# A change to a kernel

A Trainium2 kernel in raw Bass. Each change is traced through the code before it is run; then its result is given, and at the end why.

## The inputs

From the reference program:

~~~python
kernel_name = 'mk_decoder_preln_d1_seqx_r4_b667c4'
~~~

The reference program's inputs, by name, type and shape:

~~~text
x: float32 [4, 512, 256]
ctx_1024: float32 [4, 1601, 256]
L0_attn_Wz_f: float32 [256, 256]
L0_attn_bz_f: float32 [256]
L0_attn_Wh_f: float32 [256, 256]
L0_attn_bh_f: float32 [256]
L0_attn_Wz_b: float32 [256, 256]
L0_attn_bz_b: float32 [256]
L0_attn_Wh_b: float32 [256, 256]
L0_attn_bh_b: float32 [256]
L0_attn_W_out: float32 [512, 256]
L0_attn_b_out: float32 [256]
L0_xattn_Wq: float32 [256, 256]
L0_xattn_Wk: float32 [256, 256]
L0_xattn_Wv: float32 [256, 256]
L0_ffn_Wq: float32 [256, 512]
L0_ffn_bq: float32 [512]
L0_ffn_bn_gamma: float32 [64]
L0_ffn_bn_beta: float32 [64]
L0_ffn_sub_key0: float32 [32, 32]
L0_ffn_sub_key1: float32 [32, 32]
L0_ffn_expert_down: float32 [256, 256]
L0_ffn_expert_up: float32 [256, 256]
~~~

## The kernel

This version passes the check below. Parts that the changes do not touch are left out, as marked.

~~~python
import concourse.bass as bass
from concourse import mybir
from contextlib import ExitStack
F32 = mybir.dt.float32
F32R = mybir.dt.float32r
ALU = mybir.AluOpType
ACT = mybir.ActivationFunctionType
AX = mybir.AxisListType
P = 128
BATCH, SEQ, D = 4, 512, 256
TOKENS = BATCH * SEQ
TPB = SEQ // P
TILES = TOKENS // P
DC = D // P
CTX = 1601
CT = -(-CTX // P)
# ... lines 17 to 22 left out
HEADS, QD = 8, 64
HALF = QD // 2
KEYS, TOPK, EXPERTS = 32, 4, 256
QC = HEADS * QD // P
ATT_SCALE = float(D) ** -0.5
# ... lines 28 to 30 left out
    def sb(self, name, shape, dt=F32):
        return self.ctx.enter_context(self.nc.sbuf_tensor(f"{self.name}_{name}", shape, dt))
    def ps(self, name, shape, dt=F32):
        return self.ctx.enter_context(self.nc.psum_tensor(f"{self.name}_{name}", shape, dt))
    def sem(self, name):
        return self.ctx.enter_context(self.nc.semaphore(f"{self.name}_{name}"))
# ... lines 37 to 56 left out
        last = pe.matmul(out, ll, rh, start=False, stop=(i == n - 1))
    return last
def rstd_tail(dve, link, ve, root, y, t, u, rstd):
    link(dve.reciprocal(y, root))
    link(dve.tensor_tensor(t, y, y, ALU.mult))
    link(dve.scalar_tensor_tensor(out=u, in0=t, scalar=-0.5, in1=ve, op0=ALU.mult, op1=ALU.mult))
    return dve.scalar_tensor_tensor(out=rstd, in0=u, scalar=1.5, in1=y, op0=ALU.add, op1=ALU.mult)
def stage_gru(nc, keep, d):
    x_all, ident, mv2 = keep["x"], keep["ident"], keep["mv2"]
    Mh, Ml, WvTh, WvTl = keep["Mh"], keep["Ml"], keep["WvTh"], keep["WvTl"]
    q0h, q0l = keep["qT0"]
    with ExitStack() as ctx:
        st = Stage(nc, ctx, "gru")
        LEFT = keep["moments_left"]
        ZB = 3
# ... lines 72 to 83 left out
        ve, root, y0, t0, u0, rstd = (st.sb(n, [P, TILES]) for n in ("ve", "root", "y0", "t0", "u0", "rstd"))
# ... lines 85 to 89 left out
        hT = st.sb("hT", [P, 2, 2 * DC, SEQ])
        pT = st.ps("pT", [P, DC, SEQ])
        pP = st.ps("pP", [P, 4, SEQ])
        pO = st.ps("pO", [P, 2, 2, D])
# ... lines 94 to 100 left out
        ve_ready, root_ready, nbias_ready = st.sem("ve_ready"), st.sem("root_ready"), st.sem("nbias_ready")
# ... lines 102 to 104 left out
        proj_mm, gates, relu_ready, g_ready, zg_ready, h_ready = (
            st.sem(n) for n in ("proj_mm", "gates", "relu_ready", "g_ready", "zg_ready", "h_ready"))
        ve2_ready, x0_mm, x0_high, x0_low, q0_mm, q0_high = (
            st.sem(n) for n in ("ve2_ready", "x0_mm", "x0_high", "x0_low", "q0_mm", "q0_high"))
        xb_ready, out_mm, x2_ready = st.sem("xb_ready"), st.sem("out_mm"), st.sem("x2_ready")
# ... lines 110 to 112 left out
        FIRST = 6
        UNITS = 2 * DC
# ... lines 115 to 117 left out
        with nc.Block() as block:
# ... lines 119 to 163 left out
            def _(act):
# ... lines 165 to 189 left out
                for b in range(BATCH):
                    for u in range(UNITS):
                        n, way, ch = b * UNITS + u, u // DC, u % DC
                        for i in pieces_at(n):
                            act.wait_ge(ld_piece[i % RAW], 16 * (i // RAW + 1))
                            _, raw, hi, _ = pieces[i]
# ... lines 196 to 225 left out
            def _(dve):
                chained = [0]
                def link(ins):
                    chained[0] += 1
                    ins.then_inc(dve_chain, 1)
                    dve.wait_ge(dve_chain, chained[0])
# ... lines 232 to 282 left out
                def scan(b, u):
# ... lines 284 to 288 left out
                    keepg, add = c[:, n % ZB], z[:, n % ZB]
                    if u >= DC:
                        keepg, add = c[:, n % ZB, ::-1], z[:, n % ZB, ::-1]
# ... lines 292 to 356 left out
            def _(pe):
# ... lines 358 to 373 left out
                def output(b, t):
                    if t == 0:
                        pe.wait_ge(h_ready, UNITS * (b + 1))
                        if b >= 1:
                            pe.wait_ge(x2_ready, b)
                    for k in range(2 * DC):
                        last = pe.matmul(pO[:, t // 2, t % 2], hT[:, b % 2, k, t * P:(t + 1) * P], wout[:, k],
                                         start=(k == 0), stop=(k == 2 * DC - 1))
                    last.then_inc(out_mm, 1)
                def last_output(b):
                    def add(k, t):
# ... lines 385 to 441 left out
def stage_attention(nc, keep, d):
    x_all, ident, mv2, mv3 = keep["x"], keep["ident"], keep["mv2"], keep["mv3"]
# ... lines 444 to 446 left out
    KB = -(-CPAD // SEQ)
    RING = 3
    GROUPS = [range(i, min(i + 4, CT)) for i in range(0, CT, 4)]
# ... lines 450 to 479 left out
    with ExitStack() as ctx:
        st = Stage(nc, ctx, "att")
        ve, root, y0, t0, u0, rstd = (st.sb(n, [P, TILES]) for n in ("ve", "root", "y0", "t0", "u0", "rstd"))
# ... lines 483 to 495 left out
        pS = st.ps("pS", [P, KB * SEQ])
        pA = st.ps("pA", [P, SEQ])
        pR = st.ps("pR", [P, RING, SEQ])
        dve_chain, root_ready, ve_ready, xn_ready = (st.sem(n) for n in ("dve_chain", "root_ready", "ve_ready", "xn_ready"))
# ... lines 500 to 502 left out
        score_mm, max_ready, exp_ready, rinv_ready = (st.sem(n) for n in ("score_mm", "max_ready", "exp_ready", "rinv_ready"))
# ... lines 504 to 520 left out
        def half(it, which, n):
# ... lines 522 to 543 left out
        with nc.Block() as block:
            @block.sync
            def _(sp):
# ... lines 547 to 551 left out
            def _(pool):
                for m in (cTh[1], cTl[1]):
                    pool.memset(m[:, :, CTX:CPAD].bitcast(F32), 0.0).then_inc(pad_set, 1)
                for g in range(TILES):
                    for i in pieces_at(g):
                        pool.wait_ge(piece_hi, i + 1)
                        wait_context(pool, i)
                        _, raw, hi, lo = pieces[i]
                        pool.tensor_tensor(lo, raw(i % RAW), hi.bitcast(F32), ALU.subtract).then_inc(piece_lo, 1)
            @block.scalar
            def _(act):
# ... lines 563 to 577 left out
                def piece_high(i):
                    act.wait_ge(ld_piece[i % RAW], 16 * (i // RAW + 1))
                    wait_context(act, i)
                    _, raw, hi, _ = pieces[i]
                    act.activation(hi, raw(i % RAW), ACT.Copy).then_inc(piece_hi, 1)
                for g in range(TILES + 2):
                    if 0 <= g - 2 < TILES:
                        values(g - 2)
                    left = list(pieces_at(g)) if g < TILES else []
                    for it in SLOTS[g]:
                        if it[0] == "E":
# ... lines 589 to 592 left out
                            act.activation(prob[:, g % 2], pS[:, 0:CTX], ACT.Exp, bias=nmax[:, g % 2:g % 2 + 1],
                                           scale=ATT_SCALE, accum_out=rowsum[:, g % 2:g % 2 + 1]).then_inc(exp_ready, 1)
# ... lines 595 to 604 left out
            def _(dve):
                chained = [0]
                def note(ins):
                    ins.then_inc(dve_chain, 1)
                    chained[0] += 1
                    return chained[0]
                def link(ins):
                    dve.wait_ge(dve_chain, note(ins))
# ... lines 613 to 630 left out
                def output(g):
                    n = place[("O", g, 0)]
                    dve.wait_ge(bank_full, n + 1)
                    dve.tensor_tensor(x_all[:, g], pR[:, n % RING, 0:D], x_all[:, g], ALU.add).then_inc(bank_free, 1)
# ... lines 635 to 638 left out
                def row_max(g):
                    h = g % 2
                    for j in range(KB):
                        for it in lows(g, j):
                            low(it)
                        dve.wait_ge(score_mm, KB * g + j + 1)
# ... lines 645 to 650 left out
                    dve.tensor_scalar(nmax[:, h:h + 1], tmax[:, h:h + 1], -ATT_SCALE, None, ALU.mult).then_inc(max_ready, 1)
                left = range(keep["moments_left"] * TPB, TILES)
# ... lines 653 to 658 left out
                dve.tensor_scalar(ve[:, TPB:], mv2[:, TPB:, 1], LN_EPS, None, ALU.add).then_inc(ve_ready, 1)
                for g in range(TILES + 2):
# ... lines 661 to 675 left out
                    if g == 0:
                        dve.wait_ge(root_ready, 1)
# ... lines 678 to 680 left out
                    if g == TPB + 1:
                        dve.wait_ge(x3_ready, TPB)
                        dve.tensor_scalar(ve[:, 0:TPB], mv3[:, 0:TPB, 1], LN_EPS, None, ALU.add).then_inc(ve_ready, 1)
                    if g == TILES - 1:
                        dve.wait_ge(root_ready, 2)
# ... lines 686 to 688 left out
            def _(pe):
                def scores(g):
                    b, t = g // TPB, g % TPB
                    if b >= 1:
                        pe.wait_ge(bank_free, place[("Q", b, DC - 1)] + 1)
                    if b >= 1 and t == 0:
                        pe.wait_ge(piece_lo, PIECES * b)
                        pe.wait_ge(pad_set, 2)
                    if g >= 1:
                        pe.wait_ge(exp_ready, g)
                    for j in range(KB):
                        for it in between_scores(g, j):
                            item(it)
                        a, e = j * SEQ, min((j + 1) * SEQ, CPAD)
                        split_products(pe, pS[:, a:e], [
                            (tuple(q[:, k, t * P:(t + 1) * P] for q in qT[b % 2]),
                             (cTh[b % 2][:, k, a:e], cTl[b % 2][:, k, a:e])) for k in range(DC)]).then_inc(score_mm, 1)
                def item(it):
# ... lines 707 to 728 left out
                    elif kind == "Q":
                        pe.wait_ge(bank_free, place[("X", a, DC - 1)] + 1)
# ... lines 731 to 748 left out
                for g in range(TILES + 2):
                    if g < TILES:
                        scores(g)
                    for it in SLOTS[g]:
                        if it[0] not in "ES" and it not in early(g):
                            item(it)
def stage_ffn(nc, keep, d):
    x_all, ident, mv3 = keep["x"], keep["ident"], keep["mv3"]
    wqh, wql = keep["wqh"], keep["wql"]
# ... lines 758 to 766 stand in the diff
    QS = BATCH * QC
    ES = BATCH * DC
    with ExitStack() as ctx:
        st = Stage(nc, ctx, "ffn")
        down = st.sb("down", [P, DC, D])
        dnh, dnl = (st.sb(n, [P, DC, D], F32R) for n in ("dnh", "dnl"))
        up = st.sb("up", [P, DC, D])
        bq = st.sb("bq", [P, QC])
# ... lines 775 to 811 stand in the diff
        pK = pN = st.ps("pK", [P, SEQ])
        pB = st.ps("pB", [P, SEQ])
        def query_bank(n):
            return pO[:, n % 4] if n % 4 < 2 else pS[:, n % 4 - 2]
        def expert_bank(m):
            return pO[:, m % 4] if m % 4 < 2 else pT[:, m % 4 - 2]
        ld_down, ld_small, ld_key, ld_up = st.sem("ld_down"), st.sem("ld_small"), st.sem("ld_key"), st.sem("ld_up")
        zeroed, pair_ready, const_ready, dve_chain = (st.sem(n) for n in ("zeroed", "pair_ready", "const_ready", "dve_chain"))
        ve_ready, root_ready, down_high, down_low = (st.sem(n) for n in ("ve_ready", "root_ready", "down_high", "down_low"))
        keyn_ready, key_mm, key_ready = st.sem("keyn_ready"), st.sem("key_mm"), st.sem("key_ready")
        xn_ready, xT_mm, xTh_ready, xTl_ready = (st.sem(n) for n in ("xn_ready", "xT_mm", "xTh_ready", "xTl_ready"))
# ... lines 823 to 844 stand in the diff
            elif n < FIRST_ACT:
                eng.wait_ge(q_ready_pool, QC * (n - FIRST_POOL) + chunks)
            else:
                eng.wait_ge(q_ready_act, QC * (n - FIRST_ACT) + chunks)
# ... lines 849 to 857 stand in the diff
                sp.dma_start(bq[:], d["fbq"]).then_inc(ld_small, 16)
                sp.dma_start(affine[:], d["bn"]).then_inc(ld_small, 16)
                sp.dma_start(down[:], d["downT"].rearrange("(k p) n -> p k n", p=P)).then_inc(ld_down, 16)
# ... lines 861 to 868 stand in the diff
                    sp.wait_ge(y_ready, i + 1)
                    sp.dma_start(o[i], x_all[:, i]).then_inc(stored, 16)
                sp.wait_ge(stored, 16 * TILES)
# ... lines 872 to 902 stand in the diff
                    if i < LASTS:
                        outer(pool, i, 0, HEADS // 2).then_inc(prod_ready, 1)
                        pool.wait_ge(prod_ready, i + 1)
                        last = prod[:, i % PB, 0, EXPERTS - 1:EXPERTS]
# ... lines 907 to 919 stand in the diff
                        last = act.activation(xTs[b][0][:, k], pT[:, k], ACT.Copy)
                    last.then_inc(xTh_ready, 1)
                act.wait_ge(ld_small, 32)
                for b in range(BATCH):
                    for j in range(QC):
                        n = b * QC + j
                        act.wait_ge(query_mm, n + 1)
                        act.activation(qT[:, j, b * SEQ:(b + 1) * SEQ], query_bank(n), ACT.Identity,
                                       bias=bq[:, j:j + 1]).then_inc(query_read, 1)
# ... lines 929 to 940 stand in the diff
                        act.activation(q, q, ACT.Identity, scale=bn[:, 0:1], bias=bn[:, 1:2])\
                            .then_inc(q_ready_act, 1)
                def squared(n):
                    if n >= 1:
                        act.wait_ge(norm_mm, n)
                    for c in range(QC):
# ... lines 947 to 994 stand in the diff
                chained = [0]
                def note(ins):
                    ins.then_inc(dve_chain, 1)
                    chained[0] += 1
                    return chained[0]
                def need(count):
                    dve.wait_ge(dve_chain, count)
                def link(ins):
                    need(note(ins))
# ... lines 1004 to 1011 left out
                def low(b):
                    dve.wait_ge(xTh_ready, b)
                    for k in range(DC):
                        last = dve.tensor_tensor(xTs[b][1][:, k], pT[:, k], xTs[b][0][:, k].bitcast(F32), ALU.subtract)
# ... lines 1016 to 1022 stand in the diff
                link(dve.tensor_reduce(ku[:], keysq[:], AX.X, ALU.add))
                dve.tensor_scalar(k2[:], ku[:], NORM_EPS ** 2, None, ALU.max).then_inc(ve_ready, 1)
                for b in range(BATCH):
                    for j in range(QC):
                        n = b * QC + j
                        dve.wait_ge(query_read, n + 1)
                        last = dve.bn_stats(stats[:, n], qT[:, j, b * SEQ:(b + 1) * SEQ])
                        if j == 1 and b + 1 < BATCH:
                            low(b + 1)
# ... lines 1032 to 1040 stand in the diff
                    if b == 1:
                        dve.wait_ge(key_mm, 1)
                        dve.tensor_copy(keyT[:], pK[:, 0:P]).then_inc(key_ready, 1)
                link(last)
                dve.bn_aggr(mv[:], stats[:]).then_inc(mv_ready, 1)
                dve.wait_ge(avg_mm, 1)
                dve.tensor_scalar(avg[:, 1:2], pB[:, 1:2], BN_EPS, None, ALU.add)
# ... lines 1048 to 1056 stand in the diff
                def normed(n):
                    for c in range(QC):
                        q = qT[:, c, n * COLS:(n + 1) * COLS]
# ... lines 1060 to 1147 stand in the diff
                    dve.wait_ge(weight_mm, i - PB + 1)
                    a = note(outer(dve, i, 0, 1))
# ... lines 1150 to 1204 stand in the diff
                    pe.wait_ge(xn_ready, b)
                    if b >= 2:
# ... lines 1207 to 1212 left out
                def expert_product(m):
                    b, c = m // DC, m % DC
                    if m < 2:
                        pe.wait_ge(query_read, QS - 3 + m)
                    elif m < 4:
                        pe.wait_ge(xTl_ready, BATCH - 1)
                    else:
                        pe.wait_ge(gelu_ready, m - 3)
                    split_products(pe, expert_bank(m), [
                        ((dnh[:, k, c * P:(c + 1) * P], dnl[:, k, c * P:(c + 1) * P]), (xTs[b][0][:, k], xTs[b][1][:, k]))
                        for k in range(DC)]).then_inc(expert_mm, 1)
                def norms(n):
                    pe.wait_ge(sq_ready, n + 1)
                    if n >= 1:
                        pe.wait_ge(n2_ready, n)
                    for t in range(PER):
                        for c in range(QC):
                            a = t * HALVES + 4 * c
                            last = pe.matmul(pN[:, a:a + 4], sq[:, c, t * P:(t + 1) * P], group_of[:], start=True, stop=True)
                    last.then_inc(norm_mm, 1)
                def scores(i):
                    wait_query(pe, i // PER, QC)
                    if i >= 2:
                        pe.wait_ge(s_ready, i - 1)
                    for c in range(QC):
                        last = pe.matmul(pS[:, i % 2, c * P:(c + 1) * P], qT[:, c, i * P:(i + 1) * P], keyT[:],
                                         start=True, stop=True)
                    last.then_inc(score_mm, 1)
                def sum_heads(i):
# ... lines 1242 to 1262 stand in the diff
                        pe.wait_ge(xTl_ready, b)
                    for j in range(QC):
# ... lines 1265 to 1272 left out
                    if b == 1:
                        pe.wait_ge(keyn_ready, 1)
                        pe.transpose(pK[:, 0:P], keyn[:], ident[:]).then_inc(key_mm, 1)
# ... lines 1276 to 1280 left out
                for m in range(1, 3):
                    expert_product(m)
# ... lines 1283 to 1316 stand in the diff
        keep = {"x": st.sb("x", [P, TILES, D]), "ident": st.sb("ident", [P, P]), "mv2": st.sb("mv2", [P, TILES, 2]),
                "mv3": st.sb("mv3", [P, TILES, 2]), "moments_left": BATCH - 2}
        for n in ("Mh", "Ml", "WvTh", "WvTl"):
            keep[n] = st.sb(n, [P, DC, D], F32R)
# ... lines 1321 to 1363 left out
~~~

## The check

Each version is built for the chip and then run in the instruction-level simulator with its race detector on. The run must end, and the outputs must be finite and agree with the reference within bounds. A version can fail by a data race, a semaphore race, a deadlock, NaN or inf, wrong values, a read of memory that it has not written, or a refusal by the build. The simulator fills memory that was never written with NaN and refuses most reads of bytes that still belong to an earlier tile.

## Change 1, to the kernel above

~~~diff
--- before.py
+++ after.py
@@ -758,9 +758,11 @@
     PER = 2
     GROUPS = TILES // PER
     HALVES = 2 * HEADS
-    ROW = KEYS + TOPK
-    ABOVE = 8.0
+    PAD = TOPK
+    ROW = KEYS + PAD
+    ABOVE = 3.0e38
     FIRSTS = EXPERTS // KEYS
+    NEAR = KEYS + FIRSTS
     COLS = PER * P
     WEIGH, SUM = 5, 3
     PB = 3
@@ -775,37 +777,35 @@
         affine = st.sb("affine", [P, 2])
         key = st.sb("key", [P, P])
         keysq, keyn, keyT = st.sb("keysq", [P, P]), st.sb("keyn", [P, P]), st.sb("keyT", [P, P])
-        k2, kroot, ky, kt, ku, kinv = (st.sb(n, [P, 1]) for n in ("k2", "kroot", "ky", "kt", "ku", "kinv"))
+        k2, ku, kinv = (st.sb(n, [P, 1]) for n in ("k2", "ku", "kinv"))
         pair = st.sb("pair", [P, P])
         group_of = st.sb("group_of", [P, 4])
-        ve, root, y0, t0, u0, rstd = (st.sb(n, [P, TILES]) for n in ("ve", "root", "y0", "t0", "u0", "rstd"))
+        mhalf = st.sb("mhalf", [P, 1])
+        ve, rstd = (st.sb(n, [P, TILES]) for n in ("ve", "rstd"))
         xn = st.sb("xn", [P, 2, TPB, D])
         xTs = [keep["xT0"]] + [[st.sb(f"xT{b}{n}", [P, DC, SEQ], F32R) for n in "hl"] for b in range(1, BATCH)]
         qT = st.sb("qT", [P, QC, TOKENS])
         gT = st.sb("gT", [P, DC, TOKENS])
         stats = st.sb("stats", [P, QS, 6])
         mv, avg = st.sb("mv", [P, 2]), st.sb("avg", [P, 2])
-        nmean, diff, bve, broot, by, bt, bu, brstd = (
-            st.sb(n, [P, 1]) for n in ("nmean", "diff", "bve", "broot", "by", "bt", "bu", "brstd"))
+        nmean, diff, bve, brstd = (st.sb(n, [P, 1]) for n in ("nmean", "diff", "bve", "brstd"))
         bn = st.sb("bn", [P, 2])
         sq = st.sb("sq", [P, QC, COLS])
-        n2, nroot, ny, nt, nu, ninv = (st.sb(n, [P, 2, PER * HALVES]) for n in ("n2", "nroot", "ny", "nt", "nu", "ninv"))
-        s = st.sb("s", [P, 2, PER, HALVES, ROW])
-        picked = st.sb("picked", [P, PER, HALVES, ROW])
+        n2, ninv = (st.sb(n, [P, 2, PER * HALVES]) for n in ("n2", "ninv"))
+        s = st.sb("s", [P, 2, PER, HEADS, 2 * ROW])
+        picked = st.sb("picked", [P, PER, HEADS, 2 * ROW])
         top = st.sb("top", [P, 2, PER, HALVES, 2 * TOPK])
-        e = st.sb("e", [P, 2, PER, HALVES, KEYS])
-        etop = st.sb("etop", [P, 2, PER, HALVES, TOPK])
-        total = st.sb("total", [P, PER, HEADS, 2])
-        inv = st.sb("inv", [P, PER, HEADS, 2])
-        both = st.sb("both", [P, PER * HEADS])
-        raw1 = st.sb("raw1", [P, PER * HEADS, FIRSTS])
-        sum1, rest, restn = (st.sb(n, [P, PER, HEADS]) for n in ("sum1", "rest", "restn"))
+        ttop = st.sb("ttop", [P, 2, PER * HALVES, TOPK])
+        e = st.sb("e", [P, 2, PER, HEADS, NEAR])
+        total = st.sb("total", [P, PER * HEADS, 2])
+        inv = st.sb("inv", [P, PER * HEADS, 2])
+        near = st.sb("near", [P, 2, PER * HEADS, NEAR])
+        share = st.sb("share", [P, PER * HEADS, FIRSTS])
+        own = st.sb("own", [P, PER])
         first = st.sb("first", [P, 2, PER, HEADS, FIRSTS])
-        second = st.sb("second", [P, 2, PER, HEADS, KEYS])
         clamped = st.sb("clamped", [P, 2, PER])
         prod = st.sb("prod", [P, PB, HEADS, EXPERTS])
         hT = st.sb("hT", [P, 2, DC, P])
-        y = st.sb("y", [P, 2, D])
         pT = pW = st.ps("pT", [P, DC, SEQ])
         pO = st.ps("pO", [P, 2, SEQ])
         pS = st.ps("pS", [P, 2, SEQ])
@@ -823,22 +823,18 @@
         query_mm, query_read, expert_mm, gelu_ready = (
             st.sem(n) for n in ("query_mm", "query_read", "expert_mm", "gelu_ready"))
         mv_ready, avg_mm, bn_ready = st.sem("mv_ready"), st.sem("avg_mm"), st.sem("bn_ready")
-        sq_ready, norm_mm, n2_ready, nroot_ready = (
-            st.sem(n) for n in ("sq_ready", "norm_mm", "n2_ready", "nroot_ready"))
+        sq_ready, norm_mm, n2_ready, ninv_ready = (
+            st.sem(n) for n in ("sq_ready", "norm_mm", "n2_ready", "ninv_ready"))
         q_ready_dve, q_ready_pool, q_ready_act = (st.sem(n) for n in ("q_ready_dve", "q_ready_pool", "q_ready_act"))
-        score_mm, s_ready, top_ready, e_ready, etop_ready = (
-            st.sem(n) for n in ("score_mm", "s_ready", "top_ready", "e_ready", "etop_ready"))
-        weights_ready, prod_ready, prod_done, part_ready, weight_mm, h_ready, out_mm = (
-            st.sem(n) for n in ("weights_ready", "prod_ready", "prod_done", "part_ready", "weight_mm", "h_ready", "out_mm"))
-        out_read, y_ready, stored = st.sem("out_read"), st.sem("y_ready"), st.sem("stored")
-        ADD = WEIGH + 2
-        POOL_ADDS = TILES - WEIGH
+        score_mm, s_ready, scaled, top_ready, e_ready, ttop_ready, etop_ready, picked_ready = (
+            st.sem(n) for n in ("score_mm", "s_ready", "scaled", "top_ready", "e_ready", "ttop_ready", "etop_ready",
+                                "picked_ready"))
+        weights_ready, prod_ready, prod_done, weight_mm, h_ready, out_mm = (
+            st.sem(n) for n in ("weights_ready", "prod_ready", "prod_done", "weight_mm", "h_ready", "out_mm"))
+        y_ready, stored = st.sem("y_ready"), st.sem("stored")
         FIRST_POOL, FIRST_ACT = 2, 4
-        LEFT = TILES - WEIGH + 1
         LASTS = TILES - PER
         SHARE = 5
-        FOLDED = (4, 2)
-        FOLD_AT = (12, 13)
         def wait_query(eng, n, chunks):
             if n < FIRST_POOL:
                 eng.wait_ge(q_ready_dve, QC * n + chunks)
@@ -849,9 +845,10 @@
         def outer(eng, i, a, b):
             n, t = i // PER, i % PER
             shape = [P, b - a, FIRSTS, KEYS]
+            second = near[:, n % 2, t * HEADS + a:t * HEADS + b, 0:KEYS]
             return eng.tensor_tensor(prod[:, i % PB, a:b].rearrange("p h (i j) -> p h i j", j=KEYS),
                                      first[:, n % 2, t, a:b].unsqueeze(3).broadcast_to(shape),
-                                     second[:, n % 2, t, a:b].unsqueeze(2).broadcast_to(shape), ALU.mult)
+                                     second.unsqueeze(2).broadcast_to(shape), ALU.mult)
         with nc.Block() as block:
             @block.sync
             def _(sp):
@@ -861,8 +858,8 @@
                 sp.wait_ge(zeroed, 1)
                 for h in range(2):
                     for half in range(2):
-                        q = (2 * h + half) * HALF
-                        sp.dma_start(key[q:q + HALF, q:q + HALF], d["keys"][half]).then_inc(ld_key, 16)
+                        r, q = (2 * h + 1 - half) * HALF, (2 * h + half) * HALF
+                        sp.dma_start(key[r:r + HALF, q:q + HALF], d["keys"][half]).then_inc(ld_key, 16)
                 sp.dma_start(up[:], d["up"].rearrange("(c p) n -> p c n", p=P)).then_inc(ld_up, 16)
                 o = d["out"].rearrange("b (t p) d -> (b t) p d", p=P)
                 for i in range(TILES):
@@ -872,31 +869,51 @@
             @block.gpsimd
             def _(pool):
                 pool.memset(key[:], 0.0).then_inc(zeroed, 1)
+                pool.memset(mhalf[:], -0.5).then_inc(const_ready, 1)
+                def inverse_root(out, value):
+                    return pool.tensor_tensor(out, value, mhalf[:].broadcast_to([P, out.shape[1]]), ALU.pow)
+                pool.wait_ge(const_ready, 1)
+                pool.wait_ge(ve_ready, 1)
+                inverse_root(rstd[:, TPB:], ve[:, TPB:]).then_inc(root_ready, 1)
                 pool.memset(pair[:], 0.0).then_inc(pair_ready, 1)
                 pool.memset(group_of[:], 0.0).then_inc(const_ready, 1)
                 for n, off in enumerate((0, QD, -QD)):
                     pool.wait_ge(pair_ready, n + 1)
                     pool.affine_select(out=pair[:], in_=pair[:], compare_op=ALU.not_equal, fill=0.5, base=off,
                                        pattern=[[-1, P]], channel_multiplier=1).then_inc(pair_ready, 1)
-                pool.wait_ge(const_ready, 1)
+                pool.wait_ge(ve_ready, 2)
+                inverse_root(kinv[:], k2[:]).then_inc(root_ready, 1)
+                pool.wait_ge(root_ready, 2)
+                pool.wait_ge(const_ready, 2)
                 pool.wait_ge(pair_ready, 4)
                 for q in range(4):
-                    pool.memset(group_of[q * HALF:(q + 1) * HALF, q:q + 1], 1.0).then_inc(const_ready, 1)
-                pool.wait_ge(const_ready, 5)
-                pool.memset(s[:, :, :, :, KEYS:ROW], ABOVE).then_inc(const_ready, 1)
+                    pool.memset(group_of[q * HALF:(q + 1) * HALF, q ^ 1:(q ^ 1) + 1], 1.0).then_inc(const_ready, 1)
+                pool.wait_ge(const_ready, 6)
+                pool.memset(s[:, :, :, :, 0:PAD], ABOVE).then_inc(const_ready, 1)
+                pool.memset(s[:, :, :, :, 2 * ROW - PAD:], ABOVE).then_inc(const_ready, 1)
+                pool.wait_ge(ve_ready, 3)
+                inverse_root(brstd[:], bve[:]).then_inc(root_ready, 1)
                 pool.wait_ge(bn_ready, 1)
                 for n in range(FIRST_POOL, FIRST_ACT):
                     for c in range(QC):
                         q = qT[:, c, n * COLS:(n + 1) * COLS]
                         pool.tensor_scalar(q, q, bn[:, 0:1], bn[:, 1:2], ALU.mult, ALU.add).then_inc(q_ready_pool, 1)
-                def add_output(i):
-                    pool.wait_ge(out_read, i + 1)
-                    pool.tensor_tensor(x_all[:, i], y[:, i % 2], x_all[:, i], ALU.add).then_inc(y_ready, 1)
-                for i in range(TILES):
+                def inverse_norms(n):
+                    pool.wait_ge(n2_ready, n + 1)
+                    inverse_root(ninv[:, n % 2], n2[:, n % 2]).then_inc(ninv_ready, 1)
+                def scale(i):
                     n, t = i // PER, i % PER
-                    if t == 0:
-                        for j in range(max(i - ADD, 0), i - ADD + PER):
-                            add_output(j)
+                    pool.wait_ge(s_ready, i + 1)
+                    pool.wait_ge(ninv_ready, n + 1)
+                    if n >= 2:
+                        pool.wait_ge(weights_ready, n - 1)
+                    by = ninv[:, n % 2, t * HALVES:(t + 1) * HALVES].rearrange("p (h s) -> p h s", s=2)
+                    pool.tensor_tensor(e[:, n % 2, t, :, 0:KEYS], s[:, n % 2, t, :, PAD:ROW],
+                                       by[:, :, 0:1].broadcast_to([P, HEADS, KEYS]), ALU.mult)
+                    pool.tensor_tensor(e[:, n % 2, t, :, KEYS:NEAR], s[:, n % 2, t, :, ROW:ROW + FIRSTS],
+                                       by[:, :, 1:2].broadcast_to([P, HEADS, FIRSTS]), ALU.mult).then_inc(scaled, 1)
+                def products(i):
+                    n, t = i // PER, i % PER
                     pool.wait_ge(weights_ready, n + 1)
                     if i >= PB:
                         pool.wait_ge(weight_mm, i - PB + 1)
@@ -907,13 +924,20 @@
                         pool.tensor_tensor(last, last, clamped[:, n % 2, t:t + 1], ALU.add).then_inc(prod_done, 1)
                         outer(pool, i, HEADS // 2, HEADS).then_inc(prod_done, 1)
                     else:
-                        outer(pool, i, SHARE, HEADS).then_inc(part_ready, 1)
-                for i in range(TILES - ADD, POOL_ADDS):
-                    add_output(i)
+                        outer(pool, i, SHARE, HEADS).then_inc(prod_done, 1)
+                inverse_norms(0)
+                scale(0)
+                scale(1)
+                inverse_norms(1)
+                for n in range(GROUPS):
+                    for t in range(PER):
+                        if n + 1 < GROUPS:
+                            scale(PER * (n + 1) + t)
+                        products(PER * n + t)
+                    if n + 2 < GROUPS:
+                        inverse_norms(n + 2)
             @block.scalar
             def _(act):
-                act.wait_ge(ve_ready, 1)
-                act.activation(root[:, TPB:], ve[:, TPB:], ACT.Sqrt).then_inc(root_ready, 1)
                 def high(b):
                     act.wait_ge(xT_mm, b)
                     for k in range(DC):
@@ -929,12 +953,8 @@
                         if j == 1 and b + 1 < BATCH:
                             high(b + 1)
                     if b == 0:
-                        act.wait_ge(ve_ready, 2)
-                        act.activation(kroot[:], k2[:], ACT.Sqrt).then_inc(root_ready, 1)
                         act.wait_ge(ld_down, 16)
                         act.activation(dnh[:], down[:], ACT.Copy).then_inc(down_high, 1)
-                act.wait_ge(ve_ready, 3)
-                act.activation(broot[:], bve[:], ACT.Sqrt).then_inc(root_ready, 1)
                 def normed(n):
                     for c in range(QC):
                         q = qT[:, c, n * COLS:(n + 1) * COLS]
@@ -947,48 +967,51 @@
                         wait_query(act, n, c + 1)
                         last = act.activation(sq[:, c], qT[:, c, n * COLS:(n + 1) * COLS], ACT.Square)
                     last.then_inc(sq_ready, 1)
-                def norm_root(n):
-                    act.wait_ge(n2_ready, n + 1)
-                    act.activation(nroot[:, n % 2], n2[:, n % 2], ACT.Sqrt).then_inc(nroot_ready, 1)
+                def gelu(m):
+                    b, c = m // DC, m % DC
+                    act.wait_ge(expert_mm, m + 1)
+                    act.activation(gT[:, c, b * SEQ:(b + 1) * SEQ], expert_bank(m), ACT.Gelu).then_inc(gelu_ready, 1)
+                def take_scores(i):
+                    act.wait_ge(score_mm, i + 1)
+                    if i >= 2 * PER:
+                        act.wait_ge(picked_ready, i - 2 * PER + 1)
+                        act.wait_ge(scaled, i - 2 * PER + 1)
+                    act.activation(s[:, (i // PER) % 2, i % PER, :, PAD:2 * ROW - PAD],
+                                   pS[:, i % 2].rearrange("p (h k) -> p h k", k=2 * KEYS), ACT.Copy).then_inc(s_ready, 1)
                 def exponentials(i):
                     n, t = i // PER, i % PER
-                    act.wait_ge(s_ready, i + 1)
-                    if n >= 2:
-                        act.wait_ge(weights_ready, n - 1)
-                    act.activation(e[:, n % 2, t], s[:, n % 2, t, :, 0:KEYS], ACT.Exp).then_inc(e_ready, 1)
+                    act.wait_ge(scaled, i + 1)
+                    act.activation(e[:, n % 2, t], e[:, n % 2, t], ACT.Exp).then_inc(e_ready, 1)
+                def top_exponentials(n):
+                    act.wait_ge(ttop_ready, n + 1)
+                    act.activation(ttop[:, n % 2], ttop[:, n % 2], ACT.Exp).then_inc(etop_ready, 1)
                 def read_output(i):
                     act.wait_ge(out_mm, i + 1)
-                    if i >= 2:
-                        act.wait_ge(y_ready, i - 1)
-                    act.activation(y[:, i % 2], pO[:, i % 2, 0:D], ACT.Copy).then_inc(out_read, 1)
-                for n in range(2):
-                    squared(n)
-                    norm_root(n)
+                    act.activation(x_all[:, i], pO[:, i % 2, 0:D], ACT.Copy).then_inc(y_ready, 1)
+                for m in range(3):
+                    gelu(m)
+                take_scores(0)
+                take_scores(1)
+                squared(0)
+                squared(1)
+                for m in range(3, ES):
+                    gelu(m)
                 squared(2)
                 for n in range(GROUPS):
-                    if n >= 1 and n + 1 < GROUPS:
-                        if n + 1 >= FIRST_ACT:
-                            normed(n + 1)
-                        if n + 1 > 2:
-                            squared(n + 1)
                     for t in range(PER):
                         i = PER * n + t
+                        if 2 <= i + 1 < TILES:
+                            take_scores(i + 1)
                         exponentials(i)
-                        if t == 0 and i - WEIGH - 1 >= 0:
+                        if t == PER - 1:
+                            top_exponentials(n)
+                        if i - WEIGH - 1 >= 0:
                             read_output(i - WEIGH - 1)
-                    act.wait_ge(top_ready, 2 * PER * (n + 1))
-                    act.activation(etop[:, n % 2], top[:, n % 2, :, :, TOPK:], ACT.Exp).then_inc(etop_ready, 1)
-                    if n >= 1 and n + 1 < GROUPS:
-                        norm_root(n + 1)
-                    if PER * n - WEIGH >= 0:
-                        read_output(PER * n - WEIGH)
-                    if n == 0:
-                        for m in range(ES):
-                            b, c = m // DC, m % DC
-                            act.wait_ge(expert_mm, m + 1)
-                            act.activation(gT[:, c, b * SEQ:(b + 1) * SEQ], expert_bank(m), ACT.Gelu)\
-                                .then_inc(gelu_ready, 1)
-                for i in range(TILES - WEIGH - 1, POOL_ADDS):
+                        if t == 0 and 3 <= n + 2 < GROUPS:
+                            if n + 2 >= FIRST_ACT:
+                                normed(n + 2)
+                            squared(n + 2)
+                for i in range(TILES - WEIGH - 1, TILES):
                     read_output(i)
             @block.vector
             def _(dve):
@@ -1016,7 +1039,6 @@
                     last.then_inc(xTl_ready, 1)
                 dve.tensor_scalar(ve[:, TPB:], mv3[:, TPB:, 1], LN_EPS, None, ALU.add).then_inc(ve_ready, 1)
                 dve.wait_ge(root_ready, 1)
-                link(rstd_tail(dve, link, ve[:, TPB:], root[:, TPB:], y0[:, TPB:], t0[:, TPB:], u0[:, TPB:], rstd[:, TPB:]))
                 normalise(1)
                 dve.wait_ge(ld_key, 64)
                 link(dve.tensor_tensor(keysq[:], key[:], key[:], ALU.mult))
@@ -1032,9 +1054,7 @@
                             if b + 2 < BATCH:
                                 normalise(b + 2)
                     if b == 0:
-                        dve.wait_ge(ve_ready, 2)
                         dve.wait_ge(root_ready, 2)
-                        link(rstd_tail(dve, link, k2[:], kroot[:], ky[:], kt[:], ku[:], kinv[:]))
                         dve.tensor_scalar(keyn[:], key[:], kinv[:], None, ALU.mult).then_inc(keyn_ready, 1)
                         dve.wait_ge(down_high, 1)
                         dve.tensor_tensor(dnl[:], down[:], dnh[:].bitcast(F32), ALU.subtract).then_inc(down_low, 1)
@@ -1048,9 +1068,7 @@
                 dve.tensor_scalar(nmean[:], pB[:, 0:1], -1.0, None, ALU.mult)
                 link(dve.tensor_tensor(diff[:], mv[:, 0:1], pB[:, 0:1], ALU.subtract))
                 dve.tensor_scalar(bve[:], diff[:], diff[:], avg[:, 1:2], ALU.mult, ALU.add).then_inc(ve_ready, 1)
-                dve.wait_ge(ve_ready, 3)
                 dve.wait_ge(root_ready, 3)
-                link(rstd_tail(dve, link, bve[:], broot[:], by[:], bt[:], bu[:], brstd[:]))
                 link(dve.tensor_tensor(bn[:, 0:1], affine[:, 0:1], brstd[:], ALU.mult))
                 dve.tensor_scalar(bn[:, 1:2], bn[:, 0:1], nmean[:], affine[:, 1:2], ALU.mult, ALU.add).then_inc(bn_ready, 1)
                 dve.wait_ge(bn_ready, 1)
@@ -1060,88 +1078,64 @@
                         dve.tensor_scalar(q, q, bn[:, 0:1], bn[:, 1:2], ALU.mult, ALU.add).then_inc(q_ready_dve, 1)
                 def squares(n):
                     dve.wait_ge(norm_mm, n + 1)
+                    if n >= 2:
+                        dve.wait_ge(ninv_ready, n - 1)
                     dve.tensor_scalar(n2[:, n % 2], pN[:, 0:PER * HALVES], NORM_EPS ** 2, None, ALU.max)\
                         .then_inc(n2_ready, 1)
-                def inverse_norm_steps(n):
-                    h = n % 2
-                    yy, t, u = ny[:, h], nt[:, h], nu[:, h]
-                    dve.wait_ge(nroot_ready, n + 1)
-                    a = note(dve.reciprocal(yy, nroot[:, h]))
-                    yield
-                    need(a)
-                    a = note(dve.tensor_tensor(t, yy, yy, ALU.mult))
-                    yield
-                    need(a)
-                    a = note(dve.scalar_tensor_tensor(out=u, in0=t, scalar=-0.5, in1=n2[:, h], op0=ALU.mult,
-                                                      op1=ALU.mult))
-                    yield
-                    need(a)
-                    norms_at.append(note(dve.scalar_tensor_tensor(out=ninv[:, h], in0=u, scalar=1.5, in1=yy,
-                                                                  op0=ALU.add, op1=ALU.mult)))
-                    yield
                 def top_scores(i):
                     n, t = i // PER, i % PER
                     h = n % 2
-                    dve.wait_ge(score_mm, i + 1)
-                    need(norms_at[n])
-                    if n >= 2:
-                        dve.wait_ge(e_ready, PER * (n - 1))
-                    scale = ninv[:, h, t * HALVES:(t + 1) * HALVES].unsqueeze(2).broadcast_to([P, HALVES, KEYS])
-                    dve.tensor_tensor(s[:, h, t, :, 0:KEYS], pS[:, i % 2].rearrange("p (g k) -> p g k", k=KEYS),
-                                      scale, ALU.mult).then_inc(s_ready, 1)
-                    if t > 0 and i >= WEIGH:
-                        weigh(i - WEIGH)
                     dve.wait_ge(s_ready, i + 1)
-                    if n >= 2:
-                        dve.wait_ge(etop_ready, n - 1)
                     for g in range(HALVES):
-                        ins = dve.max(top[:, h, t, g], s[:, h, t, g])
+                        a = (g % 2) * ROW
+                        ins = dve.max(top[:, h, t, g], s[:, h, t, g // 2, a:a + ROW])
                         if g % HEADS == HEADS - 1:
                             ins.then_inc(top_ready, 1)
+                    if i >= WEIGH:
+                        weigh(i - WEIGH)
                     if i == 0:
+                        squares(0)
+                    if i == 1:
                         squares(1)
+                    dve.wait_ge(top_ready, 2 * i + 2)
+                    if t == PER - 1:
+                        dve.wait_ge(ninv_ready, n + 1)
+                        dve.tensor_tensor(ttop[:, h], top[:, h, :, :, TOPK:].rearrange("p t g k -> p (t g) k"),
+                                          ninv[:, h].unsqueeze(2).broadcast_to([P, PER * HALVES, TOPK]),
+                                          ALU.mult).then_inc(ttop_ready, 1)
                     for g in range(HALVES):
-                        if g % HEADS == 0:
-                            dve.wait_ge(top_ready, 2 * i + g // HEADS + 1)
-                        last = dve.match_replace(picked[:, t, g], top[:, h, t, g], s[:, h, t, g], ABOVE)
-                    picked_at.append(note(last))
-                def weights(n, norm_step):
+                        a = (g % 2) * ROW
+                        last = dve.match_replace(picked[:, t, g // 2, a:a + ROW], top[:, h, t, g],
+                                                 s[:, h, t, g // 2, a:a + ROW], ABOVE)
+                    last.then_inc(picked_ready, 1)
+                def weights(n):
                     h = n % 2
-                    mark = picked[:].rearrange("p t (h s) k -> p (t h) s k", s=2)
-                    ex = e[:, h].rearrange("p t (h s) k -> p (t h) s k", s=2)
+                    mark = picked[:].rearrange("p t h k -> p (t h) k")[:, :, PAD:PAD + NEAR]
+                    ex = e[:, h].rearrange("p t h k -> p (t h) k")
                     dve.wait_ge(etop_ready, n + 1)
-                    sums = note(dve.tensor_reduce(total[:].rearrange("p t h s -> p (t h s)"),
-                                                  etop[:, h].rearrange("p t g k -> p (t g) k"), AX.X, ALU.add))
+                    sums = note(dve.tensor_reduce(total[:].rearrange("p h s -> p (h s)"), ttop[:, h], AX.X, ALU.add))
                     dve.wait_ge(e_ready, PER * (n + 1))
-                    need(picked_at[PER * n + PER - 1])
-                    own = note(dve.scalar_tensor_tensor(out=raw1[:], in0=mark[:, :, 0, 0:FIRSTS], scalar=ABOVE / 2,
-                                                        in1=ex[:, :, 0, 0:FIRSTS], op0=ALU.is_gt, op1=ALU.mult))
+                    dve.wait_ge(picked_ready, PER * (n + 1))
+                    if n >= 2:
+                        dve.wait_ge(prod_done, 2 * PER * (n - 1))
+                    masked = note(dve.scalar_tensor_tensor(out=near[:, h], in0=mark, scalar=ABOVE / 2, in1=ex,
+                                                           op0=ALU.is_gt, op1=ALU.mult))
                     need(sums)
                     inverse = note(dve.reciprocal(inv[:], total[:]))
-                    if n >= 2:
-                        dve.wait_ge(prod_done, 2 * PER * (n - 1))
-                    dve.scalar_tensor_tensor(out=second[:, h].rearrange("p t h k -> p (t h) k"),
-                                             in0=mark[:, :, 1, 0:KEYS], scalar=ABOVE / 2, in1=ex[:, :, 1],
-                                             op0=ALU.is_gt, op1=ALU.mult)
-                    need(own)
-                    owned = note(dve.tensor_reduce(sum1[:].rearrange("p t h -> p (t h)"), raw1[:], AX.X, ALU.add))
                     need(inverse)
-                    product = note(dve.tensor_tensor(both[:].rearrange("p (t h) -> p t h", t=PER), inv[:, :, :, 0],
-                                                     inv[:, :, :, 1], ALU.mult))
-                    next(norm_step)
+                    need(masked)
+                    part = [P, PER * HEADS, FIRSTS]
+                    shares = note(dve.tensor_tensor(share[:], near[:, h, :, KEYS:NEAR], inv[:, :, 1:2].broadcast_to(part),
+                                                    ALU.mult))
+                    need(shares)
+                    owned = note(dve.tensor_reduce(own[:], share[:].rearrange("p (t h) i -> p t (h i)", t=PER), AX.X,
+                                                   ALU.add))
+                    ins = dve.tensor_tensor(first[:, h].rearrange("p t h i -> p (t h) i"), share[:],
+                                            inv[:, :, 0:1].broadcast_to(part), ALU.mult)
+                    note(ins)
                     need(owned)
-                    left = note(dve.tensor_tensor(rest[:], total[:, :, :, 0], sum1[:], ALU.subtract))
-                    next(norm_step)
-                    need(left)
-                    left = note(dve.tensor_tensor(restn[:], rest[:], inv[:, :, :, 0], ALU.mult))
-                    next(norm_step)
-                    need(left)
-                    dve.tensor_reduce(clamped[:, h], restn[:], AX.X, ALU.add)
-                    need(product)
-                    dve.tensor_tensor(first[:, h].rearrange("p t h i -> p (t h) i"), raw1[:],
-                                      both[:].unsqueeze(2).broadcast_to([P, PER * HEADS, FIRSTS]),
-                                      ALU.mult).then_inc(weights_ready, 1)
-                    next(norm_step)
+                    dve.tensor_scalar(clamped[:, h], own[:], -1.0, float(HEADS), ALU.mult, ALU.add)\
+                        .then_inc(weights_ready, 1)
                 def shared_products(i):
                     n, t = i // PER, i % PER
                     dve.wait_ge(weights_ready, n + 1)
@@ -1150,55 +1144,30 @@
                     outer(dve, i, 1, SHARE)
                     last = prod[:, i % PB, 0, EXPERTS - 1:EXPERTS]
                     need(a)
-                    parts_at.append(note(dve.tensor_tensor(last, last, clamped[:, n % 2, t:t + 1], ALU.add)))
-                def fold(i):
-                    dve.wait_ge(part_ready, i - LASTS + 1)
-                    need(parts_at[i - LASTS])
-                    n = HEADS
-                    while n > FOLDED[i - LASTS]:
-                        n //= 2
-                        last = dve.tensor_tensor(prod[:, i % PB, 0:n], prod[:, i % PB, 0:n], prod[:, i % PB, n:2 * n],
-                                                 ALU.add)
-                        if n > FOLDED[i - LASTS]:
-                            link(last)
-                    last.then_inc(prod_done, 2)
+                    dve.tensor_tensor(last, last, clamped[:, n % 2, t:t + 1], ALU.add).then_inc(prod_done, 1)
                 def weigh(i):
                     dve.wait_ge(weight_mm, i + 1)
                     if i >= 2:
                         dve.wait_ge(out_mm, i - 1)
                     dve.tensor_tensor(hT[:, i % 2], pW[:, i % 2, 0:DC * P].rearrange("p (c n) -> p c n", n=P),
                                       gT[:, :, i * P:(i + 1) * P], ALU.mult).then_inc(h_ready, 1)
-                def output(i):
-                    dve.wait_ge(out_mm, i + 1)
-                    dve.wait_ge(y_ready, i)
-                    dve.tensor_tensor(x_all[:, i], pO[:, i % 2, 0:D], x_all[:, i], ALU.add).then_inc(y_ready, 1)
-                norms_at, picked_at, parts_at = [], [], []
                 normed(0)
                 normed(1)
-                squares(0)
-                for _ in inverse_norm_steps(0):
-                    pass
-                dve.wait_ge(const_ready, 6)
+                dve.wait_ge(const_ready, 8)
                 for i in range(TILES):
                     n, t = i // PER, i % PER
-                    if t == 0 and i >= WEIGH:
-                        weigh(i - WEIGH)
                     top_scores(i)
                     if t == PER - 1:
-                        if 1 <= n and n + 1 < GROUPS:
-                            squares(n + 1)
+                        if n + 2 < GROUPS:
+                            squares(n + 2)
                         if i == TILES - 1:
                             weigh(i - WEIGH + 1)
-                        weights(n, inverse_norm_steps(n + 1) if n + 1 < GROUPS else iter(range(PER * 2)))
+                        weights(n)
                 shared_products(LASTS)
+                weigh(LASTS - 2)
                 shared_products(LASTS + 1)
-                for i in range(LEFT, TILES):
-                    if i in FOLD_AT:
-                        fold(LASTS + FOLD_AT.index(i))
+                for i in range(LASTS - 1, TILES):
                     weigh(i)
-                    if i - 1 >= POOL_ADDS:
-                        output(i - 1)
-                output(TILES - 1)
             @block.tensor
             def _(pe):
                 def transposes(b):
@@ -1242,21 +1211,18 @@
                     if i >= 2:
                         pe.wait_ge(h_ready, i - 1)
                     pe.wait_ge(prod_done, 2 * (i + 1))
-                    heads = HEADS if i < LASTS else FOLDED[i - LASTS]
                     for c in range(DC):
-                        for h in range(heads):
+                        for h in range(HEADS):
                             last = pe.matmul(pW[:, i % 2, c * P:(c + 1) * P], prod[:, i % PB, h, c * P:(c + 1) * P],
-                                             ident[:], start=(h == 0), stop=(h == heads - 1))
+                                             ident[:], start=(h == 0), stop=(h == HEADS - 1), is_transpose=True)
                     last.then_inc(weight_mm, 1)
                 def mix(i):
+                    if i >= 2:
+                        pe.wait_ge(y_ready, i - 1)
+                    pe.matmul(pO[:, i % 2, 0:D], ident[:], x_all[:, i], start=True, stop=False)
                     pe.wait_ge(h_ready, i + 1)
-                    if i >= 2:
-                        if i - 2 < POOL_ADDS:
-                            pe.wait_ge(out_read, i - 1)
-                        else:
-                            pe.wait_ge(y_ready, i - 1)
                     for c in range(DC):
-                        last = pe.matmul(pO[:, i % 2, 0:D], hT[:, i % 2, c], up[:, c], start=(c == 0), stop=(c == DC - 1))
+                        last = pe.matmul(pO[:, i % 2, 0:D], hT[:, i % 2, c], up[:, c], start=False, stop=(c == DC - 1))
                     last.then_inc(out_mm, 1)
                 for b in range(BATCH):
                     if b >= 1:
@@ -1283,34 +1249,32 @@
                 pe.wait_ge(const_ready, 6)
                 pe.wait_ge(key_ready, 1)
                 pe.wait_ge(query_read, QS)
+                scores(0)
                 norms(0)
-                scores(0)
+                scores(1)
                 norms(1)
-                scores(1)
-                expert_product(3)
+                for m in range(3, ES):
+                    expert_product(m)
                 scores(2)
                 norms(2)
                 scores(3)
-                for m in range(4, ES):
-                    expert_product(m)
                 pe.wait_ge(gelu_ready, ES)
                 pe.wait_ge(ld_up, 16)
-                for i in range(TILES):
+                for i in range(2, TILES):
                     n, t = i // PER, i % PER
-                    if t == PER - 1 and 2 <= n and n + 1 < GROUPS:
-                        norms(n + 1)
-                    if 3 <= i and i + 1 < TILES:
-                        scores(i + 1)
+                    if i + 2 < TILES:
+                        scores(i + 2)
+                    if t == 0 and n + 2 < GROUPS:
+                        norms(n + 2)
                     if 0 <= i - WEIGH - 1:
                         mix(i - WEIGH - 1)
                     if 0 <= i - SUM:
                         sum_heads(i - SUM)
-                mix(TILES - WEIGH - 1)
                 for i in range(TILES - SUM, TILES):
-                    mix(i - 2)
+                    mix(i - 3)
                     sum_heads(i)
-                mix(TILES - 2)
-                mix(TILES - 1)
+                for i in range(TILES - 3, TILES):
+                    mix(i)
 def program(nc, d):
     with ExitStack() as ctx:
         st = Stage(nc, ctx, "keep")
~~~

### Trace

**Step 1, hunks in order.**
- Constants: `PAD` is 4, `ROW` stays 36, `ABOVE` becomes 3.0e38, `NEAR` is 40.
- Buffers: the root scratch tiles go. `mhalf`, `ttop`, `near`, `share` and `own` come in. `s` and `picked` become [P, .., HEADS, 72], and `e` becomes 40 wide. `y`, `second` and `etop` go.
- Semaphores: `ninv_ready`, `scaled`, `ttop_ready` and `picked_ready` are new. `part_ready`, `out_read` and `nroot_ready` go.
- `outer` reads `near[..., 0:KEYS]` in place of `second`.
- sync: the key rows of the two halves are swapped.
- gpsimd: `inverse_root` with `ALU.pow`, `group_of` column `q ^ 1`, two pad memsets, `scale` and `products`.
- scalar: the Sqrt calls go. `gelu`, `take_scores`, `top_exponentials` and a new start-up order come in, and `read_output` writes `x_all`.
- vector: the rstd tails go. `squares`, `top_scores`, `weights` and the tail are rewritten.
- tensor: `is_transpose=True` in `sum_heads`, the residual enters `mix` through `ident`, and the order of scores, norms and experts is new.

**Step 2, key layout.** For h=0, half=0, r is 32 and q is 0, so first-half features meet score columns 32..63. For half=1, r is 0 and q is 32. Each head's score columns are therefore second-half keys, then first-half keys. `group_of[q*HALF:..., q ^ 1]` sends the norm of feature group 0 to column 1, in the same order. Do the slices agree? `s` holds pads at 0:4, second keys at 4:36, first keys at 36:68 and pads at 68:72. `PAD:2*ROW-PAD` is 4:68, 64 wide, matching `2 * KEYS`. `mark` takes 4:44, which is 32 second keys and 8 first keys, and `e` has the same order. They agree.

**Step 3, arithmetic of the weights.** `total` is [P, 16, 2], with side 0 second and side 1 first. `share` is the masked first exponentials times `inv[:, :, 1:2]`, and `first` multiplies that by side 0. The product with the unscaled `near[..., 0:KEYS]` is then the full softmax product. The mass whose first index is 8 or more is `HEADS - own`, written by `float(HEADS)` with -1.0. Ranking raw scores instead of normalised ones keeps the order within a row, because the inverse norm is positive. `ABOVE` at 3.0e38 is finite in fp32 and reaches only `is_gt`; `ttop` reads only `top[..., TOPK:]`.

**Step 4, gpsimd start.** `const_ready` goes to 1 with `mhalf`, 2 with `group_of`, 6 after the four group memsets and 8 after the two pad memsets. PE waits for 6, which now includes all four group memsets. DVE waits for 8 before its first `max`. `ve_ready` 1, 2 and 3 are DVE increments met in order: `rstd`, `kinv`, `brstd`. At `ve_ready` 2, DVE has only needed `ld_key` 64, which needs `zeroed`, given first. No cycle stands here.

**Step 5, start-up order across PE and ACT.** Could the new placement of score reads before squares bind the two queues? On ACT, after the query loop, the printed code is:

`for m in range(3): gelu(m)`; `take_scores(0)`; `take_scores(1)`; `squared(0)`; `squared(1)`; `for m in range(3, ES): gelu(m)`.

On PE, after `pe.wait_ge(query_read, QS)`, it is:

`scores(0)`; `norms(0)`; `scores(1)`; `norms(1)`; experts 3 to 7; `scores(2)`.

Values by hand:
- gelu(0..2) needs `expert_mm` 3. Products 1 and 2 are issued just before this part of PE; the call for product 0 is not among the printed lines.
- PE `scores(0)`: `wait_query(pe, 0, QC)` is met by DVE's `normed(0)`. `score_mm` becomes 1.
- ACT `take_scores(0)`: `act.wait_ge(score_mm, 1)` passes and `s_ready` becomes 1.
- ACT `take_scores(1)`: `act.wait_ge(score_mm, i + 1)` asks for `score_mm` 2.
- PE `norms(0)`: `pe.wait_ge(sq_ready, n + 1)` asks for `sq_ready` 1.

Who raises `score_mm` to 2? Only `last.then_inc(score_mm, 1)` in `scores`, and the second call is `scores(1)`, which follows `norms(0)` in PE's stream. Who raises `sq_ready` to 1? Only `last.then_inc(sq_ready, 1)` in `squared`, whose first call `squared(0)` follows `take_scores(1)` in ACT's stream.

**Step 6, is there a way round?** A wait on one engine's stream holds back everything after it there. The PSUM page of the Trainium skill calls ScalarE's queue strict FIFO, and says matmuls start and complete in program order; the pull-ahead on TensorE concerns weight loads only. So `squared(0)` cannot pass `take_scores(1)`, and `scores(1)` cannot pass `norms(0)`. Could a different engine increment either semaphore? DVE increments `n2_ready`, `top_ready`, `ttop_ready`, `picked_ready`, `h_ready` and others; gpsimd increments `ninv_ready`, `scaled` and `prod_done`. Neither touches `score_mm` or `sq_ready` in the printed lines. Before the change, ACT ran `squared(0)` with no score wait ahead of it, since DVE read the scores; that freedom is gone.

The stalled state is ACT at `score_mm` >= 2 with value 1, and PE at `sq_ready` >= 1 with value 0. DVE finishes `max` for i=0, reaches `squares(0)` and stops on `norm_mm` 1. gpsimd stops in `inverse_norms(0)` on `n2_ready` 1. sync stops on `y_ready` 1. All five are held.

**Step 7, remaining places, briefly.** `mix(0)` writes `pO[:, 0]` before its `h_ready` wait, but `pe.wait_ge(gelu_ready, ES)` stands ahead of the loop, so the expert reads of that bank are over. For i >= 2, `y_ready` i-1 covers the earlier ACT read. `x_all[:, i]` is overwritten only after `out_mm` i+1, which follows the residual matmul.

`sum_heads` accumulates fp32 with `is_transpose=True`. The Trainium skill's PSUM page denies accumulation only to transposes of 1- or 2-byte elements. How the builder and simulator treat the fp32 form is not shown; a refusal by the builder would come before any run, so some doubt stays there.

`take_scores(4)` rewrites half 0 only after `picked_ready` 1 and `scaled` 1, covering both readers of its slot. `near` is rewritten at n >= 2 after `prod_done` 4(n-1), which covers group n-2. `PER * HALVES` norms columns still fit the layout of `pN`.

**Step 8, weighing.** The crossed wait in step 5 holds on every schedule, depends on no omitted line, and comes before any output is written. The fp32 transpose accumulation is the only other open point and is merely possible. The forecast is that the run stops with PE and ACT waiting on each other.

Verdict before the run: it deadlocks (chance of passing: 3 in 100).

### Result

The version deadlocked.

~~~text
DeadlockException: Deadlock detected!
simulate(): machine quiescent with 58 timeline(s) still parked — deadlock:
  core 0 I-4281: parked on SemWait { wait: SyncWait { sync_type: semaphore, id: 217, ant_name: Some("ffn_y_ready"), wait_mode: sem_ge_imm, wait_value: Some(1), wait_reg: None }, receive_overhead_ns: 0 }
  core 0 I-4358: parked on SemWait { wait: SyncWait { sync_type: semaphore, id: 198, ant_name: Some("ffn_n2_ready"), wait_mode: sem_ge_imm, wait_value: Some(1), wait_reg: None }, receive_overhead_ns: 35 }
  core 0 I-4591: parked on SemWait { wait: SyncWait { sync_type: semaphore, id: 203, ant_name: Some("ffn_score_mm"), wait_mode: sem_ge_imm, wait_value: Some(2), wait_reg: None }, receive_overhead_ns: 8 }
  core 0 I-4931: parked on SemWait { wait: SyncWait { sync_type: semaphore, id: 197, ant_name: Some("ffn_norm_mm"), wait_mode: sem_ge_imm, wait_value: Some(1), wait_reg: None }, receive_overhead_ns: 7 }
[cut]
~~~

## Trying a fix

Step 5 found it: `ffn_score_mm` 2 is ACT's `take_scores(1)`, while PE's `sq_ready` wait is in the cut part. `scores(1)` must precede `norms(0)`. The same slip recurs at i=6: `norms(5)` awaits `squared(5)`, behind `read_output(0)`, which awaits `mix(0)`. Separately, `prod_done` mixes two engines' tail increments.

~~~diff
--- before.py
+++ after.py
@@ -832,5 +832,5 @@
         weights_ready, prod_ready, prod_done, weight_mm, h_ready, out_mm = (
             st.sem(n) for n in ("weights_ready", "prod_ready", "prod_done", "weight_mm", "h_ready", "out_mm"))
-        y_ready, stored = st.sem("y_ready"), st.sem("stored")
+        y_ready, stored, part_ready = st.sem("y_ready"), st.sem("stored"), st.sem("part_ready")
         FIRST_POOL, FIRST_ACT = 2, 4
         LASTS = TILES - PER
@@ -1006,10 +1006,10 @@
                         if t == PER - 1:
                             top_exponentials(n)
-                        if i - WEIGH - 1 >= 0:
-                            read_output(i - WEIGH - 1)
                         if t == 0 and 3 <= n + 2 < GROUPS:
                             if n + 2 >= FIRST_ACT:
                                 normed(n + 2)
                             squared(n + 2)
+                        if i - WEIGH - 1 >= 0:
+                            read_output(i - WEIGH - 1)
                 for i in range(TILES - WEIGH - 1, TILES):
                     read_output(i)
@@ -1145,5 +1145,5 @@
                     last = prod[:, i % PB, 0, EXPERTS - 1:EXPERTS]
                     need(a)
-                    dve.tensor_tensor(last, last, clamped[:, n % 2, t:t + 1], ALU.add).then_inc(prod_done, 1)
+                    dve.tensor_tensor(last, last, clamped[:, n % 2, t:t + 1], ALU.add).then_inc(part_ready, 1)
                 def weigh(i):
                     dve.wait_ge(weight_mm, i + 1)
@@ -1211,5 +1211,7 @@
                     if i >= 2:
                         pe.wait_ge(h_ready, i - 1)
-                    pe.wait_ge(prod_done, 2 * (i + 1))
+                    pe.wait_ge(prod_done, min(2 * (i + 1), LASTS + i + 1))
+                    if i >= LASTS:
+                        pe.wait_ge(part_ready, i - LASTS + 1)
                     for c in range(DC):
                         for h in range(HEADS):
@@ -1251,6 +1253,6 @@
                 pe.wait_ge(query_read, QS)
                 scores(0)
+                scores(1)
                 norms(0)
-                scores(1)
                 norms(1)
                 for m in range(3, ES):
~~~

`scores(1)` needs no square, and `squared(5)` needs only `norm_mm` 5, so both cycles open. In the tail, gpsimd's products 14 and 15 could have reached `prod_done` 30 without DVE's share of 14; separate counts (gpsimd 29 and 30, DVE `part_ready` 1 and 2) prevent that. One more semaphore is taken; the last id seen is 217 of 256. The accumulating fp32 transpose and the new arithmetic remain the main doubt. Chance of passing: 82 in 100.

The patched version passed the check.

The pass shows that the cycles at start-up and i=6 are broken, and that the fp32 transpose builds and agrees with the reference in the simulator; it was not run on a chip. The patch cures the deadlock, giving up only two orders: `norms(0)` before `scores(1)`, and `read_output` before `normed` and `squared` in a group's first tile. The `read_output` move also breaks the same crossing at i=8 and i=10, which the try does not name. The try's "needs only `norm_mm` 5" leaves out `wait_query`, which ACT's own `normed(5)` meets just before. No run tested the `read_output` move or `part_ready` alone, so the need for either, the `prod_done` race included, rests on reading the code.

## Why change 1 failed

The deciding rule is that a queue's later instruction cannot satisfy its own earlier wait. The code gives the orders; the Trainium skill's PSUM page gives strict FIFO for ScalarE and program order for matmuls. Before the change, DVE read the scores, and in the loop `squared(n + 1)` led groups 2 to 6, ahead of any `read_output` of the same group. In the tail, `fold` gave both `prod_done` increments after `part_ready`. A chip would hang too.

The trace in hindsight. The forecast was right, and step 5 decided it.

Step 3 is false in "reaches only `is_gt`": the pads that hold `ABOVE` are also read by `dve.max` and `dve.match_replace`, and they fill the first four places of each `top` row. The conclusion stands, since `ttop` reads only the places after them.

Step 4 is false in "DVE has only needed `ld_key` 64": `dve.wait_ge(root_ready, 1)` stands before it, and is met by gpsimd's first root.

Step 8 is false in "the only other open point". The `norms(5)` and `read_output(0)` crossing at i=6 was open. So was `prod_done`: for i=14 PE waits for 30, and 28 plus gpsimd's two increments reach it without DVE. No run showed either one.

PE's park in step 6 is not in the printed message. The patched version keeps `is_transpose=True`, so its pass settles step 7's doubt for build and simulator, not for the chip.

To carry over. When a change moves or reorders calls that wait on other engines, write the calls of every engine involved in issue order and check that no wait needs, directly or through other engines' waits, a call that stands behind it in its own queue; repeat it at the first loop trip where each new optional call begins.
